# Rebalancing the graph layer's row work across the Pool, Scalar and Vector engines: layer-norm scaling, degree sums, the ELU epilogue, and the timing of the expert bias load

A Trainium2 kernel in raw Bass, reviewed for correctness before it was run.

## The reference

~~~python
import numpy as np
import jax
import jax.numpy as jnp
def _softmax(x, axis=-1):
    return jax.nn.softmax(x, axis=axis)
def _gelu(x):
    return jax.nn.gelu(x, approximate=True)
def _silu(x):
    return jax.nn.silu(x)
def _sigmoid(x):
    return jax.nn.sigmoid(x)
def _layernorm(x, axis=-1, eps=1e-05):
    m = jnp.mean(x, axis=axis, keepdims=True)
    v = jnp.var(x, axis=axis, keepdims=True)
    return (x - m) / jnp.sqrt(v + eps)
def _scatter_add(tgt, idx, src, axis=0):
    return tgt.at[idx].add(src)
def _segment_sum(src, seg, n):
    return jax.ops.segment_sum(src, seg, n)
kernel_name = 'mk_adj_ffn_d1_adj_r2_e1c5f3'
def setup_inputs(seed: int=0):
    np.random.seed(seed)
    _w = jnp.asarray
    def _rec_inputs():
        import jax
        import jax.numpy as jnp
        _gk = jax.random.key(seed)
        x = -0.0002928 + 1 * jax.random.normal(jax.random.fold_in(_gk, 1), (4096, 256), jnp.float32)
        _w = (1.0 + jnp.arange(4096, dtype=jnp.float32)) ** (-0.5)
        _w = _w / _w.mean()
        _pij = jnp.clip(0.000976562 * _w[:, None] * _w[None, :], 0.0, 1.0)
        _a = jax.random.uniform(jax.random.fold_in(_gk, 2), (4096, 4096)) < _pij
        _a = jnp.logical_or(_a, jnp.eye(4096, dtype=bool))
        _af = _a.astype(jnp.float32)
        _af = _af * jax.random.uniform(jax.random.fold_in(_gk, 3), (4096, 4096), jnp.float32, 0.05, 1)
        adj = _af
        return (x, adj)
    x, adj = _rec_inputs()
    def _L0_gnn_setup():
        import jax, jax.numpy as jnp
        import numpy as np
        N = 4096
        IN_C = 256
        OUT_C = 256
        key = jax.random.key(seed)
        k1, k2, k3 = jax.random.split(key, 3)
        x = jax.random.normal(k1, (N, IN_C), dtype=jnp.float32)
        adj = jax.random.uniform(k2, (N, N), dtype=jnp.float32)
        w = jax.random.uniform(k3, (IN_C, OUT_C), dtype=jnp.float32)
        return {'x': x, 'adj': adj, 'w': w}
    _L0_gnn_all = _L0_gnn_setup()
    _L0_gnn_in = {k: v for k, v in _L0_gnn_all.items() if k in ('w',)}
    del _L0_gnn_all
    def _L0_ffn_setup():
        import jax, jax.numpy as jnp
        import numpy as np
        B, S, H, E, K = (8, 2048, 256, 8, 2)
        key = jax.random.key(seed)
        ks = jax.random.split(key, 7)
        s_h = 1.0 / np.sqrt(H)
        s_2h = 1.0 / np.sqrt(2 * H)
        return {'x': jax.random.normal(ks[0], (B, S, H), dtype=jnp.float32), 'gate_w': jax.random.uniform(ks[1], (H, E), minval=-s_h, maxval=s_h, dtype=jnp.float32), 'gate_b': jax.random.uniform(ks[2], (E,), minval=-s_h, maxval=s_h, dtype=jnp.float32), 'w1': jax.random.uniform(ks[3], (E, H, 2 * H), minval=-s_h, maxval=s_h, dtype=jnp.float32), 'b1': jax.random.uniform(ks[4], (E, 2 * H), minval=-s_h, maxval=s_h, dtype=jnp.float32), 'w2': jax.random.uniform(ks[5], (E, 2 * H, H), minval=-s_2h, maxval=s_2h, dtype=jnp.float32), 'b2': jax.random.uniform(ks[6], (E, H), minval=-s_2h, maxval=s_2h, dtype=jnp.float32)}
    _L0_ffn_all = _L0_ffn_setup()
    _L0_ffn_in = {k: v for k, v in _L0_ffn_all.items() if k in ('gate_w', 'gate_b', 'w1', 'b1', 'w2', 'b2')}
    del _L0_ffn_all
    return {'x': x, 'adj': adj, 'L0_gnn_w': _L0_gnn_in['w'], 'L0_ffn_gate_w': _L0_ffn_in['gate_w'], 'L0_ffn_gate_b': _L0_ffn_in['gate_b'], 'L0_ffn_w1': _L0_ffn_in['w1'], 'L0_ffn_b1': _L0_ffn_in['b1'], 'L0_ffn_w2': _L0_ffn_in['w2'], 'L0_ffn_b2': _L0_ffn_in['b2']}
def reference(x, adj, L0_gnn_w, L0_ffn_gate_w, L0_ffn_gate_b, L0_ffn_w1, L0_ffn_b1, L0_ffn_w2, L0_ffn_b2):
    import jax
    import jax.numpy as jnp
    def _L0_gnn_ref(x, adj, w):
        import jax, jax.numpy as jnp
        import numpy as np
        N = 4096
        IN_C = 256
        OUT_C = 256
        A = adj + jnp.eye(adj.shape[0], dtype=adj.dtype)
        deg = jnp.sum(A, axis=1)
        d_inv_sqrt = jax.lax.rsqrt(deg)
        A_hat = A * d_inv_sqrt[:, None] * d_inv_sqrt[None, :]
        mm_1 = A_hat @ x
        return jax.nn.elu(mm_1 @ w)
    def _L0_ffn_ref(x, gate_w, gate_b, w1, b1, w2, b2):
        import jax, jax.numpy as jnp
        import numpy as np
        B, S, H, E, K = (8, 2048, 256, 8, 2)
        logits = jnp.einsum('bsh,he->bse', x, gate_w) + gate_b
        topk_vals, topk_idx = jax.lax.top_k(logits, K)
        topk_weights = jax.nn.softmax(topk_vals, axis=-1)
        mask = jax.nn.one_hot(topk_idx, E, dtype=topk_weights.dtype)
        weights = jnp.einsum('bske,bsk->bse', mask, topk_weights)
        h = jax.nn.relu(jnp.einsum('bsh,ehf->bsef', x, w1) + b1)
        expert_out = jnp.einsum('bsef,efh->bseh', h, w2) + b2
        return jnp.einsum('bseh,bse->bsh', expert_out, weights)
    x = x + _L0_gnn_ref(_layernorm(x, axis=-1), adj, L0_gnn_w)
    x = x + _L0_ffn_ref(_layernorm(x, axis=-1)[None], L0_ffn_gate_w, L0_ffn_gate_b, L0_ffn_w1, L0_ffn_b1, L0_ffn_w2, L0_ffn_b2)[0]
    return x
_drawn_inputs = setup_inputs
def setup_inputs(seed=0):
    import zlib
    import numpy as np
    out = dict(_drawn_inputs(seed))
    spreads = {}
    factors = {'L0_ffn_gate_b': 3.717, 'L0_ffn_b1': 8.0, 'L0_ffn_b2': 7.128}
    for name, (base, spread) in spreads.items():
        noise = np.random.default_rng([zlib.crc32(name.encode()), seed]).standard_normal(out[name].shape)
        drawn = base * np.exp(spread * noise) if base else spread * noise
        out[name] = jnp.asarray(drawn.astype(out[name].dtype))
    for name, factor in factors.items():
        out[name] = (out[name] * factor).astype(out[name].dtype)
    return out
~~~

## The kernel before

This version passed the check below.

Parts that the change does not touch are left out, as marked.

~~~python
from contextlib import ExitStack
import concourse.bass as bass
from concourse import mybir
F32 = mybir.dt.float32
F32R = mybir.dt.float32r
BF16 = mybir.dt.bfloat16
I32 = mybir.dt.int32
U32 = mybir.dt.uint32
ALU = mybir.AluOpType
ACT = mybir.ActivationFunctionType
AX = mybir.AxisListType
P = 128
N = 4096
C = 256
KC = C // P
NT = N // P
BW = 512
SUB = BW // P
NB = N // BW
NPAIR = NB // 2
PT = 2 * SUB
RING = 4
EARLY = 6
SUM_LAG = 3
YT = 2
NY = NT // YT
EPS = 1e-5
DEG, BOTH, PROD = "deg", "both", "prod"
# ... lines 29 to 49 left out
E = 8
F = 512
KF = F // P
SLOTS = 2 * NT + E - 1
PAD_ROW = 2 * N
FAR = 3.0e38
CW = 2 * NT
WIDTHS = dict(ident=P, before=P, lane=P, tile=SLOTS, expert=E, step=NT, column=CW, row=1)
# ... lines 58 to 63 left out
class Chain:
    def __init__(self, eng, sem):
        self.eng, self.sem, self.base, self.n = eng, sem, 0, 0
    def step(self, ins):
        self.n += 1
        ins.then_inc(self.sem, 1)
        self.eng.wait_ge(self.sem, self.base + self.n)
class Block:
    def __init__(self, n, kind, t, jp, ip, s, n_deg, n_both, n_prod):
        self.n, self.kind, self.t, self.jp, self.ip, self.s = n, kind, t, jp, ip, s
        self.j, self.strip, self.i = 2 * jp + s % 2, s // 2, 2 * ip + s // 2
        self.slot, self.load = n % RING, n // RING + 1
        self.multiplies = kind != DEG
        self.n_deg, self.n_both, self.n_prod = n_deg, n_both, n_prod
def blocks_of(steps):
    out, n, n_deg, n_both, n_prod = [], 0, 0, 0, 0
    for t, parts in enumerate(steps):
        both = []
        for part in parts:
            row = []
            for kind, jp, ip, s in part:
                row.append(Block(n, kind, t, jp, ip, s, n_deg, n_both, n_prod))
                n += 1
                n_deg += kind == DEG
                n_both += kind == BOTH
                n_prod += kind != DEG
            both.append(row)
        out.append(both)
    return out
def graph_layer(nc, ctx, x, adj, adj_rows, w, gate_w, gate_b, const, rows, consts, at_const, acc, lg,
                weights):
    steps = blocks_of(plan())
    every = [b for step in steps for part in step for b in part]
    at = {b.n: b for b in every}
    last_t = NPAIR - 1
    def sb(name, shape, dt=F32):
        return ctx.enter_context(nc.sbuf_tensor(name, shape, dt))
    def ps(name, shape):
        return ctx.enter_context(nc.psum_tensor(name, shape, F32))
    def sem(name):
        return ctx.enter_context(nc.semaphore(name))
# ... lines 105 to 116 left out
    wl = sb("wl", [P, KC, C], F32R)
    xtr = sb("xtr", [P, 2, YT * C], F32R)
    xtl = sb("xtl", [P, 2, YT * C], F32R)
    ones = sb("ones", [P, 1])
    stats = sb("stats", [P, PT, 6])
    mv = sb("mv", [P, NT, 2])
    rs = sb("rs", [P, 4, PT])
    dinv = sb("dinv", [P, NT])
    gw = sb("gw", [P, KC, E])
    gb = sb("gb", [P, 1, E])
    flat = "p t c -> p (t c)"
    xe = [z[:, YT * k:YT * (k + 1), :].rearrange(flat) for k in range(2)]
    ee = [z[:, YT * (k + 2):YT * (k + 3), :].rearrange(flat) for k in range(2)]
    ee_end = ee + xe
    tail_slot = every[-4].slot
    x_end = raw[:, tail_slot, :, :]
    early = [raw[:, (tail_slot + 1 + n // 2) % RING, 2 * (n % 2):2 * (n % 2) + 2, :].rearrange("p a i -> p (a i)")
             for n in range(EARLY)]
    xh = [sum_v[:, k // 2, k % 2, :] for k in range(4)]
# ... lines 136 to 143 left out
    ident = consts[:, at_const["ident"]]
    x_loaded = [sem(f"x_loaded{i}") for i in range(NPAIR)]
    raw_loaded = [sem(f"raw_loaded{i}") for i in range(RING)]
    ones_set = sem("ones_set")
    w_high = sem("w_high")
    w_low = sem("w_low")
    v_step = sem("v_step")
    var_inv = sem("var_inv")
    var_root = sem("var_root")
    xn_ready = sem("xn_ready")
    xt_made = sem("xt_made")
    xt_high = sem("xt_high")
    xt_low = sem("xt_low")
    y_made = sem("y_made")
    y_high = sem("y_high")
    y_low = sem("y_low")
    summed_a = sem("summed_a")
    summed_v = sem("summed_v")
    summed_p = sem("summed_p")
    folded_p = sem("folded_p")
    folded = sem("folded")
    deg_made = sem("deg_made")
    deg_inv = sem("deg_inv")
    deg_root = sem("deg_root")
# ... lines 168 to 170 left out
    z_added = sem("z_added")
    a_high = sem("a_high")
    a_low = sem("a_low")
    block_done = sem("block_done")
    acc_added = sem("acc_added")
    xe_loaded = [sem(f"xe_loaded{i}") for i in range(2)]
    g_ready = sem("g_ready")
    e_ready = sem("e_ready")
    relu_made = sem("relu_made")
    relu_added = sem("relu_added")
    x2_ready = sem("x2_ready")
    var2_inv = sem("var2_inv")
    var2_root = sem("var2_root")
    xh_ready = sem("xh_ready")
    xh_turned = sem("xh_turned")
    xht_ready = sem("xht_ready")
    logits_made = sem("logits_made")
    relu_end = sem("relu_end")
    x_end_loaded = sem("x_end_loaded")
    rows_stored = [sem(f"rows_stored{i}") for i in range(4)]
    lg_ready = sem("lg_ready")
    x_pair = x.rearrange("(b t p) c -> b p t c", t=PT, p=P)
    x_v = x.rearrange("(b t p) c -> b p t c", t=YT, p=P)
    rows_v = rows.rearrange("(b t p) c -> b p t c", t=YT, p=P)
    BP = PT // YT
    adj_rows_v = adj_rows.rearrange("(b r p) (jp j) -> b jp p r j", r=2, p=P, jp=NPAIR)
    def n_both(t):
        return sum(b.kind == BOTH for b in every if b.t <= t)
    def n_deg(t):
        return max(b.n_deg + 1 for b in every if b.kind == DEG and b.ip == t)
    block = ctx.enter_context(nc.Block())
    @block.sync
    def _(sp):
        def load_x(t):
            sp.dma_start(acc[:, t * PT:(t + 1) * PT, :], x_pair[t]).then_inc(x_loaded[t], 16)
        def store_rows(pair):
            for q in range(BP):
                b = pair * BP + q
                sp.wait_ge(xh_ready, b + 1)
                sp.dma_start(rows_v[b], xh[q].rearrange("p (t c) -> p t c", t=YT)).then_inc(rows_stored[q], 16)
        load_x(0)
        sp.dma_start(w_raw[:, :, :], w.rearrange("(k p) c -> p k c", p=P)).then_inc(w_loaded, 16)
        sp.dma_start(consts[:, :], const).then_inc(const_loaded, 16)
        for b in every:
            if b.n >= RING:
                old = at[b.n - RING]
                if old.kind == DEG:
                    sp.wait_ge(summed_a, old.n_deg + 1)
                if old.kind == BOTH:
                    sp.wait_ge(summed_v, old.n_both + 1)
                    sp.wait_ge(summed_p, old.n_both + 1)
                if old.multiplies:
                    sp.wait_ge(a_low, old.n_prod + 1)
            if b.kind == DEG:
                sp.dma_start(raw[:, b.slot, :, :].rearrange("p (r a) j -> p r (a j)", r=2),
                             adj_rows_v[b.ip * SUB + b.s, b.jp]).then_inc(raw_loaded[b.slot], 16)
            else:
                sp.dma_start(raw[:, b.slot, :, :], adj[b.j, b.i]).then_inc(raw_loaded[b.slot], 16)
            if b.n in (0, 1, 2):
                load_x(b.n + 1)
# ... lines 231 to 233 left out
            if b.kind == PROD and b.t == last_t and b.ip >= 2 and b.s == 3:
                store_rows(b.ip - 2)
        sp.wait_ge(a_low, every[-4].n_prod + 1)
        sp.dma_start(x_end.rearrange("p a i -> p (a i)").rearrange("p (t c) -> p t c", c=C), x_pair[last_t]
                     ).then_inc(x_end_loaded, 16)
        store_rows(NPAIR - 2)
        sp.wait_ge(block_done, every[-1].n_prod + 1)
        for n in range(EARLY):
            weights.load(sp, n, early[n])
        store_rows(NPAIR - 1)
        for q in range(4):
            sp.wait_ge(rows_stored[q], 16 * NPAIR)
    @block.gpsimd
    def _(pool):
        pool.memset(ones[:, :], 1.0).then_inc(ones_set, 1)
        for t in range(1, NPAIR):
            for b in steps[t][0]:
                if b.kind != BOTH:
                    continue
                pool.wait_ge(raw_loaded[b.slot], 16 * b.load)
                out = sum_p[:, b.strip, :, :]
                src = raw[:, b.slot, 2:4, :]
                if b.n_both:
                    pool.wait_ge(summed_p, b.n_both)
                if b.jp == 0 and b.s % 2 == 0:
                    if b.t > 1:
                        pool.wait_ge(folded, b.t - 1)
# ... lines 261 to 264 left out
            pool.tensor_tensor(sum_p[:, :, 0, :], sum_p[:, :, 0, :], sum_p[:, :, 1, :], ALU.add
                               ).then_inc(folded_p, 1)
        def load(b):
            if b >= 2:
                pool.wait_ge(relu_added, b - 1)
            pool.dma_start(xe[b % 2].rearrange("p (t c) -> p t c", t=YT), x_v[b]).then_inc(xe_loaded[b % 2], 16)
        pool.wait_ge(z_added, NPAIR)
        load(0)
        load(1)
        for b in range(NY - BP):
            pool.wait_ge(xe_loaded[b % 2], 16 * (b // 2 + 1))
            pool.wait_ge(e_ready, b + 1)
            g = acc[:, b * YT:(b + 1) * YT, :].rearrange(flat)
            pool.tensor_scalar(g, g, 0.0, None, ALU.max).then_inc(relu_made, 1)
            pool.wait_ge(relu_made, b + 1)
            pool.tensor_tensor(g, g, xe[b % 2], ALU.add).then_inc(relu_added, 1)
            if b + 2 < NY - BP:
                load(b + 2)
        for n in range(EARLY):
            weights.low_part(pool, n, early[n])
    @block.scalar
    def _(act):
        def xt_high_part(b):
            act.wait_ge(xt_made, b + 1)
            if b >= 2:
# ... lines 290 to 295 left out
        def a_high_part(b):
            act.wait_ge(raw_loaded[b.slot], 16 * b.load)
            if b.n_prod >= 2:
                act.wait_ge(block_done, b.n_prod - 1)
            act.activation(ar[:, b.n_prod % 2, :, :], raw[:, b.slot, :, :], ACT.Copy).then_inc(a_high, 1)
        def sum_rows(b):
            act.wait_ge(raw_loaded[b.slot], 16 * b.load)
            for k in range(2):
                tile = b.ip * PT + b.s * 2 + k
                half = raw[:, b.slot, 2 * k:2 * k + 2, :]
                last = act.activation(half, half, ACT.Copy, accum_out=sum_a[:, tile, b.jp:b.jp + 1])
            last.then_inc(summed_a, 1)
        def degree_root(t):
            act.wait_ge(deg_inv, t + 1)
            act.activation(rs[:, 1, :], rs[:, 0, :], ACT.Sqrt).then_inc(deg_root, 1)
        def z_high_part(t):
            act.wait_ge(dinv_ready, t + 1)
            for i in range(PT):
                n = t * PT + i
                last = act.activation(zr[:, n, :], z[:, i, :], ACT.Copy, scale=dinv[:, n:n + 1])
                if i % SUB == SUB - 1:
                    last.then_inc(z_high, 1)
        def exps(b):
            act.wait_ge(g_ready, b + 1)
            e, used = (ee[b % 2], b - 1) if b < NY - BP else (ee_end[b % BP], NY - BP)
            if b >= 2:
                act.wait_ge(x2_ready, used)
            act.activation(e, acc[:, b * YT:(b + 1) * YT, :].rearrange(flat), ACT.Exp).then_inc(e_ready, 1)
        def row_root(pair):
            act.wait_ge(var2_inv, pair + 1)
            act.activation(rs[:, 1, :], rs[:, 0, :], ACT.Sqrt).then_inc(var2_root, 1)
        def turned_rows(pair, batches):
            for q in batches:
                b = pair * BP + q
                act.wait_ge(xh_turned, b + 1)
                if pair:
                    act.wait_ge(logits_made, b - BP + 1)
                act.activation(xht[q], ps_x[:, q % 2, :], ACT.Copy).then_inc(xht_ready, 1)
        act.wait_ge(w_loaded, 16)
        act.activation(wr[:, :, :], w_raw[:, :, :], ACT.Copy).then_inc(w_high, 1)
        first = list(steps[0][0])
        for b in range(NY + 2):
            if b < NY and b % BP == 0:
                act.wait_ge(var_inv, b // BP + 1)
                act.activation(rs[:, 1, :], rs[:, 0, :], ACT.Sqrt).then_inc(var_root, 1)
            if 1 <= b <= NY:
                xt_high_part(b - 1)
            if b >= 2:
                y_high_part(b - 2)
            if b >= SUM_LAG:
                sum_rows(first.pop(0))
        while first[0].ip == 0:
            sum_rows(first.pop(0))
        for t, (before, after) in enumerate(steps):
            rest = before if t else first
            if t == 0:
                degree_root(t)
# ... lines 353 to 362 left out
            for b in after:
# ... lines 364 to 371 left out
                if last_rows and b.s == 2:
                    exps(pair * BP + 2)
                    exps(pair * BP + 3)
                if t == last_t and b.ip >= 2 and b.s >= 2:
                    turned_rows(b.ip - 2, (0, 1) if b.s == 2 else (2, 3))
                a_high_part(b)
                if last_rows and b.s == 3:
                    row_root(pair)
        turned_rows(last_t - 1, range(BP))
        for q in range(BP):
            exps(last_t * BP + q)
        for n in range(EARLY):
            weights.high_part(act, n, early[n])
        row_root(last_t)
        turned_rows(last_t, range(BP))
    @block.vector
    def _(dve):
        chain = Chain(dve, v_step)
        step = chain.step
        def newton(out, a, r, tmp, ready=None):
            step(dve.tensor_tensor(tmp, r, r, ALU.mult))
            step(dve.tensor_tensor(tmp, tmp, a, ALU.mult))
            step(dve.tensor_scalar(tmp, tmp, -0.5, 1.5, ALU.mult, ALU.add))
            last = dve.tensor_tensor(out, r, tmp, ALU.mult)
            if ready:
                last.then_inc(ready, 1)
            else:
                step(last)
        def deviations(t, inv, root):
            for i in range(PT):
                last = dve.bn_stats(stats[:, i, :], acc[:, t * PT + i, :])
            step(last)
            for i in range(PT):
                last = dve.bn_aggr(mv[:, t * PT + i, :], stats[:, i, :])
            step(last)
            step(dve.tensor_scalar(rs[:, 2, :], mv[:, t * PT:(t + 1) * PT, 1], EPS, None, ALU.add))
            dve.reciprocal(rs[:, 0, :], rs[:, 2, :]).then_inc(inv, 1)
            dve.wait_ge(root, t + 1)
            newton(rs[:, 3, :], rs[:, 2, :], rs[:, 1, :], rs[:, 0, :])
        def normalise(b):
            for i in range(b * YT, (b + 1) * YT):
                last = dve.tensor_scalar(acc[:, i, :], acc[:, i, :], mv[:, i, 0:1], rs[:, 3, i % PT:i % PT + 1],
                                         ALU.subtract, ALU.mult)
            last.then_inc(xn_ready, 1)
        def xt_low_part(b):
            dve.wait_ge(xt_high, b + 1)
            dve.tensor_tensor(xtl[:, b % 2, :], ps_x[:, b % 2, :], xtr[:, b % 2, :].bitcast(F32),
                              ALU.subtract).then_inc(xt_low, 1)
        def y_low_part(b):
            dve.wait_ge(y_high, b + 1)
            rows_ = slice(b * YT, (b + 1) * YT)
            dve.tensor_tensor(zl[:, rows_, :].rearrange(flat), ps_y[:, b % 2, :],
                              zr[:, rows_, :].rearrange(flat).bitcast(F32), ALU.subtract).then_inc(y_low, 1)
        def sum_block(b):
            dve.wait_ge(raw_loaded[b.slot], 16 * b.load)
            out = sum_v[:, b.strip, :, :]
            src = raw[:, b.slot, 0:2, :]
            if b.n_both:
                dve.wait_ge(summed_v, b.n_both)
            if b.jp == 0 and b.s % 2 == 0:
                if b.t > 1:
                    dve.wait_ge(deg_made, b.t - 1)
                dve.tensor_copy(out, src).then_inc(summed_v, 1)
            else:
                dve.tensor_tensor(out, out, src, ALU.add).then_inc(summed_v, 1)
        def fold(t):
# ... lines 438 to 443 left out
        def add_strip():
            b = pending.pop(0)
            dve.wait_ge(block_done, b.n_prod + 1)
            if strips[0]:
                dve.wait_ge(acc_added, strips[0])
            strips[0] += 1
            out = acc[:, b.i * SUB:(b.i + 1) * SUB, :]
            if b.kind == BOTH and b.jp == 0:
                dve.tensor_copy(out, ps_prod[:, b.strip, :, :]).then_inc(acc_added, 1)
            else:
                dve.tensor_tensor(out, ps_prod[:, b.strip, :, :], out, ALU.add).then_inc(acc_added, 1)
        def a_low_part(b):
            dve.wait_ge(a_high, b.n_prod + 1)
            k = b.n_prod % 2
            dve.tensor_tensor(al[:, k, :, :], raw[:, b.slot, :, :], ar[:, k, :, :].bitcast(F32),
                              ALU.subtract).then_inc(a_low, 1)
            if pending and pending[0].n_prod + 2 <= b.n_prod:
                add_strip()
            if b.s % 2 == 1:
                pending.append(b)
        def z_whole(t):
            pair = slice(t * PT, (t + 1) * PT)
            if t:
                dve.wait_ge(z_added, t)
            step(dve.tensor_tensor(z[:, :, :], zr[:, pair, :].bitcast(F32), zl[:, pair, :].bitcast(F32), ALU.add))
        def degrees(t):
            dve.wait_ge(summed_a, n_deg(t))
            step(dve.tensor_reduce(rs[:, 2, :], sum_a[:, t * PT:(t + 1) * PT, t:], AX.X, ALU.add))
            step(dve.tensor_scalar(rs[:, 2, :], rs[:, 2, :], 1.0, None, ALU.add))
            if t:
                dve.wait_ge(deg_made, t)
                step(dve.tensor_tensor(rs[:, 2, :], rs[:, 2, :], ps_x[:, 0, 0:PT], ALU.add))
            dve.reciprocal(rs[:, 0, :], rs[:, 2, :]).then_inc(deg_inv, 1)
            dve.wait_ge(deg_root, t + 1)
            newton(dinv[:, t * PT:(t + 1) * PT], rs[:, 2, :], rs[:, 1, :], rs[:, 0, :], dinv_ready)
        def z_low_part(t):
            for half in range(2):
# ... lines 481 to 486 left out
        def add_z(t):
            if strips[0]:
                dve.wait_ge(acc_added, strips[0])
            for i in range(PT):
                n = t * PT + i
                if t:
                    last = dve.scalar_tensor_tensor(acc[:, n, :], z[:, i, :], dinv[:, n:n + 1], acc[:, n, :],
                                                    ALU.mult, ALU.add)
                else:
                    last = dve.tensor_scalar(acc[:, n, :], z[:, i, :], dinv[:, n:n + 1], None, ALU.mult)
            last.then_inc(z_added, 1)
            dve.wait_ge(z_added, t + 1)
        def scale_rows(b):
            dve.wait_ge(acc_added, strips[0])
            for i in range(b * YT, (b + 1) * YT):
                last = dve.tensor_scalar(acc[:, i, :], acc[:, i, :], dinv[:, i:i + 1], None, ALU.mult)
            last.then_inc(g_ready, 1)
        def x2(b):
            a = acc[:, b * YT:(b + 1) * YT, :].rearrange(flat)
            e = ee[b % 2]
            if b < NY - BP:
                dve.wait_ge(relu_added, b + 1)
            else:
                dve.wait_ge(relu_end, b - (NY - BP) + 1)
                e = ee_end[b % BP]
            dve.scalar_tensor_tensor(a, e, 1.0, a, ALU.min, ALU.add).then_inc(x2_ready, 1)
        def relu_x(b):
            a = acc[:, b * YT:(b + 1) * YT, :].rearrange(flat)
            dve.wait_ge(x_end_loaded, 16)
            dve.wait_ge(e_ready, b + 1)
            dve.scalar_tensor_tensor(a, a, 0.0, x_end[:, b % BP, :], ALU.max, ALU.add).then_inc(relu_end, 1)
        def normalise_rows(pair):
            for q in range(BP):
                b = pair * BP + q
                if pair:
                    dve.wait_ge(rows_stored[q], 16 * pair)
                    dve.wait_ge(xh_turned, b - BP + 1)
                for i in range(YT):
                    n = b * YT + i
                    last = dve.tensor_scalar(xh[q][:, i * C:(i + 1) * C], acc[:, n, :], mv[:, n, 0:1],
                                             rs[:, 3, n % PT:n % PT + 1], ALU.subtract, ALU.mult)
                last.then_inc(xh_ready, 1)
        def deviations2(pair):
            deviations(pair, var2_inv, var2_root)
        dve.wait_ge(w_high, 1)
        dve.tensor_tensor(wl[:, :, :], w_raw[:, :, :], wr[:, :, :].bitcast(F32), ALU.subtract).then_inc(w_low, 1)
        for b in range(NY + 2):
            if b < NY and b % BP == 0:
                dve.wait_ge(x_loaded[b // BP], 16)
                deviations(b // BP, var_inv, var_root)
            if b < NY:
                normalise(b)
            if 1 <= b <= NY:
                xt_low_part(b - 1)
            if b >= 2:
                y_low_part(b - 2)
        for t, (before, after) in enumerate(steps):
            z_whole(t)
            if t:
                both = [b for b in before if b.multiplies]
                for b in both[:-2]:
                    sum_block(b)
                    a_low_part(b)
# ... lines 550 to 554 left out
            degrees(t)
            z_low_part(t)
            for b in after:
                if b.kind == DEG:
                    continue
                pair = b.ip - 1
                if t == last_t and b.ip:
                    if b.s == 0:
                        scale_rows(pair * BP)
                        scale_rows(pair * BP + 1)
                    if b.s == 2:
                        scale_rows(pair * BP + 2)
                        scale_rows(pair * BP + 3)
                a_low_part(b)
                if b.ip == 0 and b.s == 1:
                    add_z(t)
                if t == last_t and b.ip:
                    if b.s == 0:
                        x2(pair * BP)
                    if b.s == 1:
                        x2(pair * BP + 1)
                    if b.s == 2:
                        x2(pair * BP + 2)
                        x2(pair * BP + 3)
                        dve.wait_ge(x2_ready, (pair + 1) * BP)
                    if b.s == 3:
                        deviations2(pair)
                        normalise_rows(pair)
        while pending:
            add_strip()
        for q in range(BP):
            scale_rows(last_t * BP + q)
        for q in range(BP):
            relu_x(last_t * BP + q)
        for q in range(BP):
            x2(last_t * BP + q)
        dve.wait_ge(x2_ready, NY)
        deviations2(last_t)
        normalise_rows(last_t)
        dve.wait_ge(logits_made, NY)
        dve.wait_ge(gate_loaded, 32)
        dve.tensor_tensor(lg[:, :, :], ps_gate, gb[:, :, :].broadcast_to([P, NT, E]), ALU.add).then_inc(lg_ready, 1)
        dve.wait_ge(lg_ready, 1)
    @block.tensor
    def _(pe):
        def transposes(b):
            pe.wait_ge(xn_ready, b + 1)
            if b >= 2:
                pe.wait_ge(xt_low, b - 1)
# ... lines 604 to 608 left out
        def y_tiles(b):
# ... lines 610 to 620 left out
            last.then_inc(y_made, 1)
        def product_group(first, added, j_tile, between=None):
            for s in range(4):
                strip, half = s // 2, s % 2
                pe.wait_ge(a_low, first + (s + 1))
                if half == 0 and added is not None:
                    pe.wait_ge(acc_added, added + strip)
                for i in range(SUB):
                    for sub in range(SUB):
# ... lines 630 to 640 left out
        def degrees(t):
# ... lines 642 to 645 left out
            last.then_inc(deg_made, 1)
        def turn_rows(first, batches):
            for q in batches:
                pe.wait_ge(xh_ready, first + (q + 1))
                if q >= 2:
                    pe.wait_ge(xht_ready, first + (q - 1))
                for m in range(YT * KC):
                    last = pe.transpose(ps_x[:, q % 2, m * P:(m + 1) * P], xh[q][:, m * P:(m + 1) * P], ident)
                last.then_inc(xh_turned, 1)
        def row_logits(first, batches):
            for q in batches:
                pe.wait_ge(xht_ready, first + (q + 1))
                for i in range(YT):
                    out = ps_y[:, 0, bass.ds((first + q) * (YT * E) + i * E, E)]
# ... lines 660 to 663 left out
                last.then_inc(logits_made, 1)
        def logits_step(first, s):
            if s:
                row_logits(first, (2 * s - 2, 2 * s - 1))
# ... lines 668 to 672 left out
        for b in range(NY + 1):
            if b < NY:
                transposes(b)
            if b:
                y_tiles(b - 1)
        pe.wait_ge(y_low, NY)
        for t, (before, after) in enumerate(steps):
            lower = [b for b in before if b.multiplies]
# ... lines 681 to 689 left out
            product_group(base, base // 2 - 1 if t else None, t * PT,
                          lambda s: pe.wait_ge(z_low, 2 * t + 2) if s == 0 else None)
            if 0 < t < last_t:
                with pe.Fori(0, t) as g:
# ... lines 694 to 703 left out
class Weights:
    COUNT = 2 * E
    def __init__(self, nc, ctx, w1, w2):
# ... lines 707 to 709 left out
        self.loaded = [ctx.enter_context(nc.semaphore(f"weights_loaded{n}")) for n in range(self.COUNT)]
        self.high_ready = ctx.enter_context(nc.semaphore("weights_high_ready"))
        self.low_ready = ctx.enter_context(nc.semaphore("weights_low_ready"))
    def tensor(self, name, chunks, width):
        return self.ctx.enter_context(self.nc.sbuf_tensor(name, [P, E, chunks, width], F32R))
    def parts(self, n):
        high, low = (self.w1r, self.w1l) if n < E else (self.w2r, self.w2l)
        return high[:, n % E].rearrange("p k f -> p (k f)"), low[:, n % E].rearrange("p k f -> p (k f)")
    def load(self, sp, n, buffer):
        src = self.w1[n] if n < E else self.w2[n - E]
        sp.dma_start(buffer.rearrange("p (k f) -> p k f", f=src.shape[1]), src.rearrange("(k p) f -> p k f", p=P)
# ... lines 721 to 724 left out
    def low_part(self, pool, n, buffer):
        high, low = self.parts(n)
        pool.wait_ge(self.high_ready, n + 1)
        pool.tensor_tensor(low, buffer, high.bitcast(F32), ALU.subtract).then_inc(self.low_ready, 1)
def route(nc, ctx, weights, b1, consts, at, lg, wts, ids, dst, tile_expert, b1a, b1_loaded):
    def sb(name, shape, dt=F32):
        return ctx.enter_context(nc.sbuf_tensor(name, shape, dt))
    def ps(name, shape):
        return ctx.enter_context(nc.psum_tensor(name, shape, F32))
    def sem(name):
        return ctx.enter_context(nc.semaphore(name))
    STAGES = 4
    stage = [b1a[:, 2 * k:2 * k + 2, :].rearrange("p e f -> p (e f)") for k in range(STAGES)]
    GROUP = 8
# ... lines 739 to 796 left out
    def _(act):
        act.wait_ge(diff_ready, 1)
        act.activation(col[:, 3, :], col[:, 2, :], ACT.Exp).then_inc(exp_ready, 1)
        matrices = list(range(EARLY, Weights.COUNT))
        for g in range(CW // GROUP):
# ... lines 802 to 811 left out
    def _(dve):
# ... lines 813 to 830 left out
        pick(l2[:, :, :], col[:, 1, :], hot2[:, :, :])
        dve.tensor_tensor(col[:, 2, :], col[:, 1, :], col[:, 0, :], ALU.subtract).then_inc(diff_ready, 1)
        dve.tensor_tensor(mask[:, :, :], hot1[:, :, :], hot2[:, :, :], ALU.add).then_inc(mask_ready, 1)
        dve.wait_ge(exp_ready, 1)
# ... lines 835 to 909 left out
class TileExperts:
    def __init__(self, eng, table, first, end):
        self.eng, self.table, self.first, self.end, self.known = eng, table, first, end, {}
    def around(self, n, q):
# ... lines 914 to 924 left out
def experts(nc, ctx, b1a, b1_loaded, b2, rows, parts, consts, at, ids, dst, tile_expert, weights):
    def sb(name, shape, dt=F32):
        return ctx.enter_context(nc.sbuf_tensor(name, shape, dt))
    def ps(name, shape):
        return ctx.enter_context(nc.psum_tensor(name, shape, F32))
    def sem(name):
        return ctx.enter_context(nc.semaphore(name))
    UNROLL = 8
    RG = 4
# ... lines 934 to 959 left out
    def is_int(q):
        return isinstance(q, int)
    def stages(eng, stage):
        bodies = (SLOTS - 4) // UNROLL
        first = 3 + UNROLL * bodies
        known = TileExperts(eng, tile_expert, 0, 3)
        for q in range(-1, 3):
            stage(q, q % 4, known.around(q, q))
        with eng.Fori(0, bodies) as i:
            known = TileExperts(eng, tile_expert, 0, UNROLL)
            for n in range(UNROLL):
                stage(i * UNROLL + (n + 3), (n + 3) % 4, known.around(n, i * UNROLL + (n + 3)))
        known = TileExperts(eng, tile_expert, first, SLOTS)
        for q in range(first, SLOTS + 1):
            stage(q, q % 4, known.around(q, q))
    @block.sync
    def _(sp):
        sp.dma_start(b2a[:, :, :], b2.rearrange("e f -> (e f)").partition_broadcast(P)).then_inc(b2_loaded, 16)
    @block.gpsimd
    def _(pool):
        def gather(q):
            if q >= RG:
                pool.wait_ge(xg_turned, q - RG + 1)
            pool.indirect_dma_start(xg[:, q % RG, :], None, rows,
                                    bass.IndirectOffsetOnAxis(ap=ids[:, q:q + 1].bitcast(U32), axis=0)
                                    ).then_inc(xg_loaded[q % RG], 16)
        def scatter(q):
            pool.wait_ge(o_ready, q + 1)
            if q >= 1:
                pool.wait_ge(yo_stored[1 - q % 2], 16 * ((q + 1) // 2))
            pool.indirect_dma_start(parts,
                                    bass.IndirectOffsetOnAxis(ap=dst[:, q:q + 1].bitcast(U32), axis=0),
                                    yo[:, q % 2, :], None).then_inc(yo_stored[q % 2], 16)
        for q in range(RG):
            gather(q)
# ... lines 995 to 1016 left out
    def _(dve):
        def stage(q, k4, known):
# ... lines 1019 to 1028 left out
            if not is_int(q) or q + 1 < SLOTS:
                dve.wait_ge(xg_high, q + 2)
                dve.tensor_tensor(xgl[:, :], ps_xt[:, 0, 0:C], xgr[:, :].bitcast(F32),
                                  ALU.subtract).then_inc(xg_low, 1)
            known.ahead()
            if not is_int(q) or q >= 1:
# ... lines 1035 to 1038 left out
                if not is_int(q) or q >= 3:
                    dve.wait_ge(yo_stored[1 - k], q * 8 - (8 if k else 16))
                dve.tensor_tensor(yo[:, 1 - k, :], ps_o[:, 1 - k, 0:C],
                                  b2a[:, bass.ds(e, 1), :].rearrange("p e f -> p (e f)"),
                                  ALU.add).then_inc(o_ready, 1)
            if not is_int(q) or 0 <= q < SLOTS:
                dve.wait_ge(h_high, q + 1)
                dve.scalar_tensor_tensor(hl[:, k, :], ps_ht[:, k, :], 0.0, hr[:, k, :].bitcast(F32),
                                         ALU.max, ALU.subtract).then_inc(h_low, 1)
        stages(dve, stage)
    @block.tensor
    def _(pe):
        ident = consts[:, at["ident"]]
        def stage(q, k4, known):
# ... lines 1053 to 1066 left out
            if not is_int(q) or q + 1 < SLOTS:
                n = q + 1
                g = (k4 + 1) % RG
                pe.wait_ge(xg_loaded[g], n * 4 + (16 - 4 * g))
                if not is_int(q) or q >= 0:
                    pe.wait_ge(xg_low, n)
# ... lines 1073 to 1095 left out
def combine(nc, ctx, parts, out, acc, wts):
    def sem(name):
        return ctx.enter_context(nc.semaphore(name))
    CT = 4
    y = ctx.enter_context(nc.sbuf_tensor("y", [P, 2, 2, CT, C], F32))
    o = ctx.enter_context(nc.sbuf_tensor("o", [P, 2, CT, C], F32))
# ... lines 1102 to 1108 left out
    NBATCH = NT // CT
# ... lines 1110 to 1136 left out
    def _(dve):
        for b in range(NBATCH):
# ... lines 1139 to 1146 left out
            ov = o[:, b % 2, :, :]
            dve.tensor_tensor(ov, ov, acc[:, b * CT:(b + 1) * CT, :], ALU.add).then_inc(out_ready, 1)
def graph_then_experts(nc, x, adj, adj_rows, w, gate_w, gate_b, w1, b1, w2, b2, const, out):
    at, width = const_slices()
    rows = nc.dram_tensor("rows", [N, C], F32, kind="Internal").ap()
    parts = nc.dram_tensor("parts", [2 * N + P, C], F32, kind="Internal").ap()
    with ExitStack() as whole:
        def sb(ctx, name, shape, dt=F32):
            return ctx.enter_context(nc.sbuf_tensor(name, shape, dt))
# ... lines 1156 to 1162 left out
        with ExitStack() as until_combine:
# ... lines 1164 to 1169 left out
            b1_loaded = until_combine.enter_context(nc.semaphore("b1_loaded"))
# ... lines 1171 to 1183 left out
def kernel(**inputs):
# ... lines 1185 to 1196 left out
    args = [nc.dram_tensor(name, v.shape, mybir.dt.from_np(v.dtype), kind="ExternalInput").ap()
            for name, v in arrays.items()]
    args.append(nc.dram_tensor("out_0", (N, C), F32, kind="ExternalOutput").ap())
# ... lines 1200 to 1203 left out
~~~

## The change

The change takes load off the Vector engine and evens out the first phase. Pool now applies both layer norms, except for the last pair of the second one. The Vector engine takes every fourth of the first sixteen degree blocks from the Scalar engine. The separate `scale_rows` pass disappears: the degree factor is folded into the Exp activation's `scale` and into the relu's second operation. The b2 broadcast load now waits until the first gather has landed.

~~~diff
--- before.py
+++ after.py
@@ -74,8 +74,11 @@
         self.j, self.strip, self.i = 2 * jp + s % 2, s // 2, 2 * ip + s // 2
         self.slot, self.load = n % RING, n // RING + 1
         self.multiplies = kind != DEG
         self.n_deg, self.n_both, self.n_prod = n_deg, n_both, n_prod
+        shared = 4 * NPAIR
+        self.by_vector = kind == DEG and n_deg < shared and n_deg % 4 == 3
+        self.n_sum = n_deg // 4 if self.by_vector else n_deg - min(n_deg, shared) // 4
 def blocks_of(steps):
     out, n, n_deg, n_both, n_prod = [], 0, 0, 0, 0
     for t, parts in enumerate(steps):
         both = []
@@ -94,8 +97,9 @@
                 weights):
     steps = blocks_of(plan())
     every = [b for step in steps for part in step for b in part]
     at = {b.n: b for b in every}
+    by_vector = [b for b in every if b.by_vector]
     last_t = NPAIR - 1
     def sb(name, shape, dt=F32):
         return ctx.enter_context(nc.sbuf_tensor(name, shape, dt))
     def ps(name, shape):
@@ -119,9 +123,10 @@
     xtl = sb("xtl", [P, 2, YT * C], F32R)
     ones = sb("ones", [P, 1])
     stats = sb("stats", [P, PT, 6])
     mv = sb("mv", [P, NT, 2])
-    rs = sb("rs", [P, 4, PT])
+    rs = sb("rs", [P, 3, PT])
+    rstd = sb("rstd", [P, NT])
     dinv = sb("dinv", [P, NT])
     gw = sb("gw", [P, KC, E])
     gb = sb("gb", [P, 1, E])
     flat = "p t c -> p (t c)"
@@ -148,8 +153,10 @@
     w_high = sem("w_high")
     w_low = sem("w_low")
     v_step = sem("v_step")
     var_inv = sem("var_inv")
+    rstd_ready = sem("rstd_ready")
+    rstd2_ready = sem("rstd2_ready")
     var_root = sem("var_root")
     xn_ready = sem("xn_ready")
     xt_made = sem("xt_made")
     xt_high = sem("xt_high")
@@ -157,8 +164,9 @@
     y_made = sem("y_made")
     y_high = sem("y_high")
     y_low = sem("y_low")
     summed_a = sem("summed_a")
+    summed_d = sem("summed_d")
     summed_v = sem("summed_v")
     summed_p = sem("summed_p")
     folded_p = sem("folded_p")
     folded = sem("folded")
@@ -173,9 +181,8 @@
     a_low = sem("a_low")
     block_done = sem("block_done")
     acc_added = sem("acc_added")
     xe_loaded = [sem(f"xe_loaded{i}") for i in range(2)]
-    g_ready = sem("g_ready")
     e_ready = sem("e_ready")
     relu_made = sem("relu_made")
     relu_added = sem("relu_added")
     x2_ready = sem("x2_ready")
@@ -193,12 +200,26 @@
     x_v = x.rearrange("(b t p) c -> b p t c", t=YT, p=P)
     rows_v = rows.rearrange("(b t p) c -> b p t c", t=YT, p=P)
     BP = PT // YT
     adj_rows_v = adj_rows.rearrange("(b r p) (jp j) -> b jp p r j", r=2, p=P, jp=NPAIR)
+    def rows_added(b):
+        return [p.n_prod for p in every if p.kind == PROD and p.t == last_t][0] // 2 + b * YT // SUB + 1
     def n_both(t):
         return sum(b.kind == BOTH for b in every if b.t <= t)
-    def n_deg(t):
-        return max(b.n_deg + 1 for b in every if b.kind == DEG and b.ip == t)
+    def n_sums(t):
+        return max(b.n_sum + 1 for b in every if b.kind == DEG and b.ip == t and not b.by_vector)
+    def normalise_rows(eng, pair):
+        eng.wait_ge(rstd2_ready, pair + 1)
+        for q in range(BP):
+            b = pair * BP + q
+            if pair:
+                eng.wait_ge(rows_stored[q], 16 * pair)
+                eng.wait_ge(xh_turned, b - BP + 1)
+            for i in range(YT):
+                n = b * YT + i
+                last = eng.tensor_scalar(xh[q][:, i * C:(i + 1) * C], acc[:, n, :], mv[:, n, 0:1],
+                                         rstd[:, n:n + 1], ALU.subtract, ALU.mult)
+            last.then_inc(xh_ready, 1)
     block = ctx.enter_context(nc.Block())
     @block.sync
     def _(sp):
         def load_x(t):
@@ -214,9 +235,9 @@
         for b in every:
             if b.n >= RING:
                 old = at[b.n - RING]
                 if old.kind == DEG:
-                    sp.wait_ge(summed_a, old.n_deg + 1)
+                    sp.wait_ge(summed_d if old.by_vector else summed_a, old.n_sum + 1)
                 if old.kind == BOTH:
                     sp.wait_ge(summed_v, old.n_both + 1)
                     sp.wait_ge(summed_p, old.n_both + 1)
                 if old.multiplies:
@@ -245,8 +266,14 @@
             sp.wait_ge(rows_stored[q], 16 * NPAIR)
     @block.gpsimd
     def _(pool):
         pool.memset(ones[:, :], 1.0).then_inc(ones_set, 1)
+        for b in range(NY):
+            pool.wait_ge(rstd_ready, b // BP + 1)
+            for i in range(b * YT, (b + 1) * YT):
+                last = pool.tensor_scalar(acc[:, i, :], acc[:, i, :], mv[:, i, 0:1], rstd[:, i:i + 1],
+                                          ALU.subtract, ALU.mult)
+            last.then_inc(xn_ready, 1)
         for t in range(1, NPAIR):
             for b in steps[t][0]:
                 if b.kind != BOTH:
                     continue
@@ -273,14 +300,18 @@
         load(1)
         for b in range(NY - BP):
             pool.wait_ge(xe_loaded[b % 2], 16 * (b // 2 + 1))
             pool.wait_ge(e_ready, b + 1)
-            g = acc[:, b * YT:(b + 1) * YT, :].rearrange(flat)
-            pool.tensor_scalar(g, g, 0.0, None, ALU.max).then_inc(relu_made, 1)
+            for n in range(b * YT, (b + 1) * YT):
+                last = pool.tensor_scalar(acc[:, n, :], acc[:, n, :], 0.0, dinv[:, n:n + 1], ALU.max, ALU.mult)
+            last.then_inc(relu_made, 1)
             pool.wait_ge(relu_made, b + 1)
-            pool.tensor_tensor(g, g, xe[b % 2], ALU.add).then_inc(relu_added, 1)
+            a = acc[:, b * YT:(b + 1) * YT, :].rearrange(flat)
+            pool.tensor_tensor(a, a, xe[b % 2], ALU.add).then_inc(relu_added, 1)
             if b + 2 < NY - BP:
                 load(b + 2)
+            if b % BP == BP - 1:
+                normalise_rows(pool, b // BP)
         for n in range(EARLY):
             weights.low_part(pool, n, early[n])
     @block.scalar
     def _(act):
@@ -315,16 +346,19 @@
                 last = act.activation(zr[:, n, :], z[:, i, :], ACT.Copy, scale=dinv[:, n:n + 1])
                 if i % SUB == SUB - 1:
                     last.then_inc(z_high, 1)
         def exps(b):
-            act.wait_ge(g_ready, b + 1)
+            act.wait_ge(acc_added, rows_added(b))
             e, used = (ee[b % 2], b - 1) if b < NY - BP else (ee_end[b % BP], NY - BP)
             if b >= 2:
                 act.wait_ge(x2_ready, used)
-            act.activation(e, acc[:, b * YT:(b + 1) * YT, :].rearrange(flat), ACT.Exp).then_inc(e_ready, 1)
-        def row_root(pair):
-            act.wait_ge(var2_inv, pair + 1)
-            act.activation(rs[:, 1, :], rs[:, 0, :], ACT.Sqrt).then_inc(var2_root, 1)
+            for i in range(YT):
+                n = b * YT + i
+                last = act.activation(e[:, i * C:(i + 1) * C], acc[:, n, :], ACT.Exp, scale=dinv[:, n:n + 1])
+            last.then_inc(e_ready, 1)
+        def row_root(pair, inv, root):
+            act.wait_ge(inv, pair + 1)
+            act.activation(rs[:, 1, :], rs[:, 0, :], ACT.Sqrt).then_inc(root, 1)
         def turned_rows(pair, batches):
             for q in batches:
                 b = pair * BP + q
                 act.wait_ge(xh_turned, b + 1)
@@ -332,18 +366,18 @@
                     act.wait_ge(logits_made, b - BP + 1)
                 act.activation(xht[q], ps_x[:, q % 2, :], ACT.Copy).then_inc(xht_ready, 1)
         act.wait_ge(w_loaded, 16)
         act.activation(wr[:, :, :], w_raw[:, :, :], ACT.Copy).then_inc(w_high, 1)
-        first = list(steps[0][0])
-        for b in range(NY + 2):
-            if b < NY and b % BP == 0:
-                act.wait_ge(var_inv, b // BP + 1)
-                act.activation(rs[:, 1, :], rs[:, 0, :], ACT.Sqrt).then_inc(var_root, 1)
-            if 1 <= b <= NY:
+        first = [b for b in steps[0][0] if not b.by_vector]
+        row_root(0, var_inv, var_root)
+        for b in range(1, NY + 2):
+            if b <= NY:
                 xt_high_part(b - 1)
             if b >= 2:
                 y_high_part(b - 2)
-            if b >= SUM_LAG:
+            if b % BP == 1 and b // BP + 1 < NPAIR:
+                row_root(b // BP + 1, var_inv, var_root)
+            if b >= SUM_LAG and first[0].ip == 0:
                 sum_rows(first.pop(0))
         while first[0].ip == 0:
             sum_rows(first.pop(0))
         for t, (before, after) in enumerate(steps):
@@ -375,15 +409,15 @@
                 if t == last_t and b.ip >= 2 and b.s >= 2:
                     turned_rows(b.ip - 2, (0, 1) if b.s == 2 else (2, 3))
                 a_high_part(b)
                 if last_rows and b.s == 3:
-                    row_root(pair)
+                    row_root(pair, var2_inv, var2_root)
         turned_rows(last_t - 1, range(BP))
         for q in range(BP):
             exps(last_t * BP + q)
         for n in range(EARLY):
             weights.high_part(act, n, early[n])
-        row_root(last_t)
+        row_root(last_t, var2_inv, var2_root)
         turned_rows(last_t, range(BP))
     @block.vector
     def _(dve):
         chain = Chain(dve, v_step)
@@ -396,9 +430,9 @@
             if ready:
                 last.then_inc(ready, 1)
             else:
                 step(last)
-        def deviations(t, inv, root):
+        def deviations(t, inv, root, ready):
             for i in range(PT):
                 last = dve.bn_stats(stats[:, i, :], acc[:, t * PT + i, :])
             step(last)
             for i in range(PT):
@@ -406,14 +440,9 @@
             step(last)
             step(dve.tensor_scalar(rs[:, 2, :], mv[:, t * PT:(t + 1) * PT, 1], EPS, None, ALU.add))
             dve.reciprocal(rs[:, 0, :], rs[:, 2, :]).then_inc(inv, 1)
             dve.wait_ge(root, t + 1)
-            newton(rs[:, 3, :], rs[:, 2, :], rs[:, 1, :], rs[:, 0, :])
-        def normalise(b):
-            for i in range(b * YT, (b + 1) * YT):
-                last = dve.tensor_scalar(acc[:, i, :], acc[:, i, :], mv[:, i, 0:1], rs[:, 3, i % PT:i % PT + 1],
-                                         ALU.subtract, ALU.mult)
-            last.then_inc(xn_ready, 1)
+            newton(rstd[:, t * PT:(t + 1) * PT], rs[:, 2, :], rs[:, 1, :], rs[:, 0, :], ready)
         def xt_low_part(b):
             dve.wait_ge(xt_high, b + 1)
             dve.tensor_tensor(xtl[:, b % 2, :], ps_x[:, b % 2, :], xtr[:, b % 2, :].bitcast(F32),
                               ALU.subtract).then_inc(xt_low, 1)
@@ -421,8 +450,14 @@
             dve.wait_ge(y_high, b + 1)
             rows_ = slice(b * YT, (b + 1) * YT)
             dve.tensor_tensor(zl[:, rows_, :].rearrange(flat), ps_y[:, b % 2, :],
                               zr[:, rows_, :].rearrange(flat).bitcast(F32), ALU.subtract).then_inc(y_low, 1)
+        def sum_rows(b):
+            dve.wait_ge(raw_loaded[b.slot], 16 * b.load)
+            first = b.ip * PT + b.s * 2
+            dve.tensor_reduce(sum_a[:, first:first + 2, b.jp:b.jp + 1],
+                              raw[:, b.slot, :, :].rearrange("p (r a) j -> p r (a j)", r=2), AX.X, ALU.add
+                              ).then_inc(summed_d, 1)
         def sum_block(b):
             dve.wait_ge(raw_loaded[b.slot], 16 * b.load)
             out = sum_v[:, b.strip, :, :]
             src = raw[:, b.slot, 0:2, :]
@@ -466,9 +501,11 @@
             if t:
                 dve.wait_ge(z_added, t)
             step(dve.tensor_tensor(z[:, :, :], zr[:, pair, :].bitcast(F32), zl[:, pair, :].bitcast(F32), ALU.add))
         def degrees(t):
-            dve.wait_ge(summed_a, n_deg(t))
+            dve.wait_ge(summed_a, n_sums(t))
+            if t == 0:
+                dve.wait_ge(summed_d, len(by_vector))
             step(dve.tensor_reduce(rs[:, 2, :], sum_a[:, t * PT:(t + 1) * PT, t:], AX.X, ALU.add))
             step(dve.tensor_scalar(rs[:, 2, :], rs[:, 2, :], 1.0, None, ALU.add))
             if t:
                 dve.wait_ge(deg_made, t)
@@ -495,13 +532,8 @@
                 else:
                     last = dve.tensor_scalar(acc[:, n, :], z[:, i, :], dinv[:, n:n + 1], None, ALU.mult)
             last.then_inc(z_added, 1)
             dve.wait_ge(z_added, t + 1)
-        def scale_rows(b):
-            dve.wait_ge(acc_added, strips[0])
-            for i in range(b * YT, (b + 1) * YT):
-                last = dve.tensor_scalar(acc[:, i, :], acc[:, i, :], dinv[:, i:i + 1], None, ALU.mult)
-            last.then_inc(g_ready, 1)
         def x2(b):
             a = acc[:, b * YT:(b + 1) * YT, :].rearrange(flat)
             e = ee[b % 2]
             if b < NY - BP:
@@ -511,36 +543,32 @@
                 e = ee_end[b % BP]
             dve.scalar_tensor_tensor(a, e, 1.0, a, ALU.min, ALU.add).then_inc(x2_ready, 1)
         def relu_x(b):
             a = acc[:, b * YT:(b + 1) * YT, :].rearrange(flat)
-            dve.wait_ge(x_end_loaded, 16)
             dve.wait_ge(e_ready, b + 1)
-            dve.scalar_tensor_tensor(a, a, 0.0, x_end[:, b % BP, :], ALU.max, ALU.add).then_inc(relu_end, 1)
-        def normalise_rows(pair):
-            for q in range(BP):
-                b = pair * BP + q
-                if pair:
-                    dve.wait_ge(rows_stored[q], 16 * pair)
-                    dve.wait_ge(xh_turned, b - BP + 1)
-                for i in range(YT):
-                    n = b * YT + i
-                    last = dve.tensor_scalar(xh[q][:, i * C:(i + 1) * C], acc[:, n, :], mv[:, n, 0:1],
-                                             rs[:, 3, n % PT:n % PT + 1], ALU.subtract, ALU.mult)
-                last.then_inc(xh_ready, 1)
+            for n in range(b * YT, (b + 1) * YT):
+                last = dve.tensor_scalar(acc[:, n, :], acc[:, n, :], 0.0, dinv[:, n:n + 1], ALU.max, ALU.mult)
+            step(last)
+            dve.tensor_tensor(a, a, x_end[:, b % BP, :], ALU.add).then_inc(relu_end, 1)
         def deviations2(pair):
-            deviations(pair, var2_inv, var2_root)
+            deviations(pair, var2_inv, var2_root, rstd2_ready)
         dve.wait_ge(w_high, 1)
         dve.tensor_tensor(wl[:, :, :], w_raw[:, :, :], wr[:, :, :].bitcast(F32), ALU.subtract).then_inc(w_low, 1)
-        for b in range(NY + 2):
-            if b < NY and b % BP == 0:
-                dve.wait_ge(x_loaded[b // BP], 16)
-                deviations(b // BP, var_inv, var_root)
-            if b < NY:
-                normalise(b)
-            if 1 <= b <= NY:
+        dve.wait_ge(x_loaded[0], 16)
+        deviations(0, var_inv, var_root, rstd_ready)
+        left = list(by_vector)
+        for b in range(1, NY + 2):
+            if b <= NY:
                 xt_low_part(b - 1)
             if b >= 2:
                 y_low_part(b - 2)
+            if b % BP == 1 and b // BP + 1 < NPAIR:
+                dve.wait_ge(x_loaded[b // BP + 1], 16)
+                deviations(b // BP + 1, var_inv, var_root, rstd_ready)
+            if b % BP == 2 and b > BP:
+                sum_rows(left.pop(0))
+        for b in left:
+            sum_rows(b)
         for t, (before, after) in enumerate(steps):
             z_whole(t)
             if t:
                 both = [b for b in before if b.multiplies]
@@ -557,15 +585,8 @@
             for b in after:
                 if b.kind == DEG:
                     continue
                 pair = b.ip - 1
-                if t == last_t and b.ip:
-                    if b.s == 0:
-                        scale_rows(pair * BP)
-                        scale_rows(pair * BP + 1)
-                    if b.s == 2:
-                        scale_rows(pair * BP + 2)
-                        scale_rows(pair * BP + 3)
                 a_low_part(b)
                 if b.ip == 0 and b.s == 1:
                     add_z(t)
                 if t == last_t and b.ip:
@@ -578,20 +599,18 @@
                         x2(pair * BP + 3)
                         dve.wait_ge(x2_ready, (pair + 1) * BP)
                     if b.s == 3:
                         deviations2(pair)
-                        normalise_rows(pair)
         while pending:
             add_strip()
-        for q in range(BP):
-            scale_rows(last_t * BP + q)
+        dve.wait_ge(x_end_loaded, 16)
         for q in range(BP):
             relu_x(last_t * BP + q)
         for q in range(BP):
             x2(last_t * BP + q)
         dve.wait_ge(x2_ready, NY)
         deviations2(last_t)
-        normalise_rows(last_t)
+        normalise_rows(dve, last_t)
         dve.wait_ge(logits_made, NY)
         dve.wait_ge(gate_loaded, 32)
         dve.tensor_tensor(lg[:, :, :], ps_gate, gb[:, :, :].broadcast_to([P, NT, E]), ALU.add).then_inc(lg_ready, 1)
         dve.wait_ge(lg_ready, 1)
@@ -973,8 +992,9 @@
         for q in range(first, SLOTS + 1):
             stage(q, q % 4, known.around(q, q))
     @block.sync
     def _(sp):
+        sp.wait_ge(xg_loaded[0], 16)
         sp.dma_start(b2a[:, :, :], b2.rearrange("e f -> (e f)").partition_broadcast(P)).then_inc(b2_loaded, 16)
     @block.gpsimd
     def _(pool):
         def gather(q):
~~~

## The check

The check is the build for the chip, then a run in the instruction-level simulator with its race detector on. The run must end, and the outputs must be finite and agree with the reference within bounds. The ways it can end:

A. it passes
B. a data race: two accesses to the same memory (SBUF, PSUM or DRAM) that nothing orders, a PSUM bank conflict among them
C. a semaphore race: a wait that different increments can meet, or an increment or clear that is not ordered with a wait and can change what the wait sees
D. deadlock or hang: instructions wait on each other for ever, whether the build finds the cycle, the simulator stops, or the run times out
E. NaN or inf turns up in an output or on the way
F. wrong values: finite, but they differ from the reference by more than the check allows
G. a read of memory that was never written or still holds another tile's data, or an access out of bounds
H. the build refuses the kernel: no space, an operand or instruction that the hardware rules do not allow, or a check of the builder such as low-precision accumulation
I. the chip stops the program with an error

## The review, before the run

**Degree blocks.** With `shared = 16`, the vector blocks are n_deg 3, 7, 11 and 15, with `n_sum` 0 to 3. The others map 0,1,2,4,5,6,8,…,14 to 0..11, and n_deg 16 maps to 12, so there are no gaps. `n_sums(0)` is 12 and `len(by_vector)` is 4. All sixteen are ip 0, because `degrees(0)` reads four jp columns for eight tiles. SP picks `summed_d` or `summed_a` per old block, so each ring slot is reloaded only after its real reader.

**Deadlock in phase one.** Vector sums at b = 6, 10 and 14, and once after the loop. Scalar sums block 8 at b = 9. That load sits behind block 7's wait on `summed_d >= 1`, which Vector meets at b = 6. Block 12 at b = 12 needs the sum at b = 10.
- `row_root` and `deviations` for pairs 1 to 3 both sit at b = 1, 5 and 9.
- `transposes(4)`, `transposes(8)` and `transposes(12)` need those pairs, so statistics always run ahead of their use.

**Scratch `rs`, `rstd`.** The last newton op now signals `ready` instead of stepping. It reads rows 0 and 1. The next writer of row 0 comes after several `step` waits, and Scalar's write of row 1 waits for a later `inv` increment. `rstd` and `mv` are per pair, so Pool's reads are disjoint from the next pair's writes.

**`exps` without `g_ready`.** `rows_added(b)` is base//2 + b//2 + 1, and strips are added in n_prod order. For b = 15 it is base//2 + 8, exactly the total.
- Strip 2·pair is added at (ip = pair, s = 3), and strip 2·pair+1 at (pair+1, s = 1). Scalar asks at s = 0 and s = 2 of pair+1, so the waits can be met.
- `ee` aliases `z`. `add_z(3)` runs at (0,1), before the first awaited strip add at (0,3), so the write is ordered after that read.

**Epilogue hazards.** Pool overwrites `acc` only after `e_ready`, and waits `relu_made` before the add. `relu_x` waits `e_ready`, which covers Vector's own strip add, then steps between its two operations. `dinv` reaches Pool through `z_added`.

**`xh_ready` with two producers.** This deserves the least trust. Pool gives increments 1 to 12 and Vector 13 to 16. Vector's own `xh_turned` wait for q = 0 only proves 9. However, `deviations2(3)` needs `var2_root` 4. Scalar gives that after `turned_rows(2)`, which waits `xh_turned` 12, and the tensor engine gives that after `xh_ready` 12. All Pool increments therefore precede Vector's first, and no wait can be met by the wrong one.

**Pool blocking in `normalise_rows`.** Pair 0 needs `rstd2_ready` 1 from Vector at (1,3).
- Pair 1 needs `rows_stored` 16 and `xh_turned` 4. Scalar already requires `xh_turned` 4 before `a_high` of (2,3), and SP issues the store after loading (2,3).
- Vector's `x2(8)` at (3,0) can therefore be reached.
- Pair 2 follows the same pattern with `store_rows(1)`.
- `xh` aliases `sum_v`, whose last readers precede Vector's `deg_made` wait.

**Legality.** Pool touches only SBUF. A mixed immediate and pointer `tensor_scalar` fits the Trainium skill's "VectorE: DVE Perf Modes" page, where a scalar operand is either an immediate or a [P, 1] operand. The reduce input is [P, 2, 1024] and its output [P, 2, 1]. The output keeps a unit axis that the existing `degrees` reduce does not, but the element counts agree. SBUF grows by 96 bytes per partition, and semaphores by two.

**Numerics.** dinv is positive, so max(a,0)·dinv equals max(a·dinv,0), and Exp with `scale` sees the same argument as before.

**Experts.** `sp.wait_ge(xg_loaded[0], 16)` is met by the first gather, issued at the head of Pool's program before its wait on the turned rows. Later increments of it only raise the count, and Pool issues them only after its wait on the turned rows, which the tensor engine makes after its own wait for that first 16.

Chances: A 86%, B 3%, C 3%, D 3%, E 0.5%, F 1%, G 0.5%, H 2.5%, I 0.5%.

Forecast: A

## The result

The version passed the check.

## An earlier try

An earlier version of this change deadlocked:

~~~text
DeadlockException: Deadlock detected!
simulate(): machine quiescent with 18 timeline(s) still parked — deadlock:
  core 0 I-105: parked on SemWait { wait: SyncWait { sync_type: semaphore, id: 158, ant_name: Some("a_low"), wait_mode: sem_ge_imm, wait_value: Some(1), wait_reg: None }, receive_overhead_ns: 0 }
  core 0 I-1402: parked on SemWait { wait: SyncWait { sync_type: semaphore, id: 154, ant_name: Some("z_high"), wait_mode: sem_ge_imm, wait_value: Some(1), wait_reg: None }, receive_overhead_ns: 7 }
  core 0 I-1403: parked on DeviceAcquire { device: Engine { engine: DVE, component: WAIT_STAGE }, role: OTHER, parts: DeviceParts { mask: 65535, mode: 0 } }
  core 0 I-1404: parked on DeviceAcquire { device: Engine { engine: DVE, component: WAIT_STAGE }, role: OTHER, parts: DeviceParts { mask: 65535, mode: 0 } }
  core 0 I-1405: parked on DeviceAcquire { device: Engine { engine: DVE, component: WAIT_STAGE }, role: OTHER, parts: DeviceParts { mask: 65535, mode: 0 } }
  core 0 I-1407: parked on DeviceAcquire { device: Engine { engine: DVE, component: WAIT_STAGE }, role: OTHER, parts: DeviceParts { mask: 65535, mode: 0 } }
[cut]
~~~

From that version to this one:

~~~diff
--- before.py
+++ after.py
@@ -370,19 +370,19 @@
         first = [b for b in steps[0][0] if not b.by_vector]
         row_root(0, var_inv, var_root)
         for b in range(1, NY + 2):
             if b <= NY:
                 xt_high_part(b - 1)
             if b >= 2:
                 y_high_part(b - 2)
             if b % BP == 1 and b // BP + 1 < NPAIR:
                 row_root(b // BP + 1, var_inv, var_root)
-            if b >= SUM_LAG:
+            if b >= SUM_LAG and first[0].ip == 0:
                 sum_rows(first.pop(0))
         while first[0].ip == 0:
             sum_rows(first.pop(0))
         for t, (before, after) in enumerate(steps):
             rest = before if t else first
             if t == 0:
                 degree_root(t)
             for n, b in enumerate(rest):
                 if t == 0 and n == 1:
~~~

## Why

The riskiest place is Scalar's first loop, and the earlier try decides it. The loop `for b in range(1, NY + 2):` runs b = 1 to 17. With `SUM_LAG` = 3, the pop condition `b >= SUM_LAG` holds on 15 trips.

Before the change Scalar had 16 blocks of ip 0. Those 15 pops stayed inside them, and the `while` took the last. Giving n_deg 3, 7, 11 and 15 to Vector leaves Scalar 12. Without `and first[0].ip == 0`, the trips b = 15, 16 and 17 pop three blocks meant for `rest = before if t else first`. With the guard, the pops end at b = 14 and `rest` is what it was before the change.

The deadlock message fits a `rest` that is too short.
- In Vector's code, `degrees(0)` comes first, then `z_low_part(0)`, then the `a_low_part` calls. I-1402, followed by instructions queued for the DVE wait stage, is parked on `z_high` at 1, so Vector is in `z_low_part(0)`.
- In Scalar's code, `degree_root(0)` comes before the `rest` loop. Vector had passed its wait on `deg_root`, so Scalar had finished the first phase.
- `z_high_part(0)` waits only for `dinv_ready`, which Vector's `newton` posts before `z_low_part(0)`. The holder was therefore not blocked by this waiter.
- A remaining `sum_rows` on Scalar waits only for a load, and the sums that free that load's slot had been made.

So Scalar most likely never issued `z_high_part(0)`. The visible line `if t == 0 and n == 1:` suggests how: with one block left in `rest`, n never reaches 1. The body of that branch and the length of `rest` are left out above, so this step is inference. The parked wait on `a_low` at 1 is a consequence, because `a_low_part` comes after `z_low_part(0)` on Vector.

**The split degree sums.** Vector sums block 3 at b = 6, block 7 at b = 10, block 11 at b = 14, and block 15 after the loop. Scalar's block 8 (b = 9) is loaded behind block 7, which needs `summed_d` at 1. Its block 12 (b = 12) is loaded behind block 11, which needs 2. Both counts are reached without Scalar's later trips. A slot wait on the wrong semaphore could let SP overwrite a block still being read; `summed_d if old.by_vector else summed_a` prevents that.

**`xh_ready` with two producers.** Pool gives 1 to 12 and Vector 13 to 16. Vector's last `deviations2` waits for `var2_root` at 4. Scalar issues that after `turned_rows(last_t - 1, range(BP))`, which waits for `xh_turned` up to 12, and the tensor engine needs `xh_ready` at 12 for it. Were `row_root(last_t, ...)` and the last pair's `exps` both moved ahead of those turned rows, Vector could add to the semaphore while Pool still owed increments (not run).

**Exp without `g_ready`.** `act.wait_ge(acc_added, rows_added(b))` counts strips in the order in which Vector adds them, and b = 15 asks for exactly the total. A value one too low would let Exp read a strip before its final add (not run). Pool scales `acc` in place only after `e_ready`, and Vector's `relu_x` waits for it too, so Exp always reads unscaled rows.

**Numerics.** dinv is positive, so `ALU.max, ALU.mult` gives relu of the scaled row, and `scale=dinv[:, n:n + 1]` gives Exp the same argument as before.

The pass shows that these orders hold together in the simulator. It does not isolate them: only the guard was run both with and without.

## On a chip

A chip run would still have to show the speed and the Exp accuracy. The Trainium skill's "SBUF — State Buffer" page says a Vector instruction in a two-port mode and a Pool instruction lock each other out of a shared port pair, and the change moves row scaling to Pool beside Vector work. No run on a chip is shown.

## The review in hindsight

The forecast was right. It was carried by the slot-by-slot trace of the degree sums ("Scalar sums block 8 at b = 9") and by the chain from `var2_root` 4 back to `xh_ready` 12, which closed the place named as least trusted.

There is one real gap. The review never set the 15 popping trips of Scalar's loop against the 12 blocks of ip 0 now in `first`, and never mentions `first[0].ip == 0`. The earlier try, which lacked that guard, deadlocked. The phrase "there are no gaps" checks the numbering of the sums, not how many the loop takes. The printed range, `SUM_LAG` and the count of 12 that the review already had for `n_sums(0)` would have shown why the guard is needed.

## What to carry to other kernels

When work items move from one engine's list to another's, recount every loop that pops from the shortened list on a fixed trip count. Here 15 pops met 12 items, ran into the next phase's blocks, and deadlocked until a guard on the item's phase was added. Be wary of work hung on a position in the remaining list, since a shorter list can leave it unissued. In a deadlock report, check whether the missing increment's own waits were already met: if they were, the instruction may never have been issued.
